# A change to a kernel

A Trainium2 kernel in raw Bass. Each change is traced through the code before it is run; then its result is given, and at the end why.

## The inputs

The reference program's inputs, by name, type and shape:

~~~text
L0_attn_x: float32 [8, 1024, 256]
L0_attn_w_down_q: float32 [128, 256]
L0_attn_w_down_kv: float32 [128, 256]
L0_attn_w_up_q: float32 [1024, 128]
L0_attn_w_up_k: float32 [1024, 128]
L0_attn_w_up_v: float32 [1024, 128]
L0_attn_w_out: float32 [256, 1024]
L0_attn_ln_scale: float32 [256]
L0_attn_ln_bias: float32 [256]
L0_ffn_gate_W: float32 [256, 8]
L0_ffn_W1: float32 [8, 256, 128]
L0_ffn_b1: float32 [8, 128]
L0_ffn_W2: float32 [8, 128, 256]
L0_ffn_b2: float32 [8, 256]
L0_ffn_Ws1: float32 [256, 128]
L0_ffn_bs1: float32 [128]
L0_ffn_Ws2: float32 [128, 256]
L0_ffn_bs2: float32 [256]
L0_ffn_route_scale: float32 []
~~~

## The kernel

This version passes the check below. Parts that the changes do not touch are left out, as marked.

~~~python
import concourse.bass as bass
from concourse import mybir
from contextlib import ExitStack
class Once:
    def __init__(self, eng):
        self.eng, self.seen = eng, {}
    def wait_ge(self, sem, value):
        if self.seen.get(sem.name, 0) < value:
            self.eng.wait_ge(sem, value)
            self.seen[sem.name] = value
class Signal:
    def __init__(self, sem, by=1, begun=0):
        self.sem, self.by, self.at, self.n = sem, by, {}, begun
    def expect(self, keys):
        for key in keys:
            self.n += self.by
            self.at[key if isinstance(key, tuple) else (key,)] = self.n
        return self
    def __call__(self, *key):
        return self.sem, self.at[key]
    def past(self, *key):
        return self.sem, self.at.get(key, 0)
class Banks:
    def __init__(self, n, uses):
        self.of = {use: i % n for i, use in enumerate(uses)}
        self.before = {use: uses[i - n] if i >= n else None for i, use in enumerate(uses)}
def macaron_kernel(nc, a, out):
    fp32, fp32r, bf16 = mybir.dt.float32, mybir.dt.float32r, mybir.dt.bfloat16
    ALU, ACT, AX = mybir.AluOpType, mybir.ActivationFunctionType, mybir.AxisListType
    NB, S, D = 8, 1024, 256
    T = S // 128
    E, H = 8, 128
    NE = E + 1
    G = 2 * E + 1
    GK = 32 + G
    GF0 = 64
    NP = 8
    GP = 2
    NPT = 6
    NAT = 4
    NH = 4
    NX = 3
    EPS = 1e-5
    SCALE = 0.125
    BIG = 3.0e38
    LAG = 3
    AHEAD = 3
    def rows(x, b):
        return x[b * S:(b + 1) * S, :].rearrange("(i p) d -> p i d", p=128)
    x1 = nc.dram_tensor("x1", [NB * S, D], fp32, kind="Internal").ap()
    x2 = nc.dram_tensor("x2", [NB * S, D], fp32, kind="Internal").ap()
    ctx = ExitStack()
    X0 = ctx.enter_context(nc.sbuf_tensor("X0", [128, T, D], fp32))
    Y0 = ctx.enter_context(nc.sbuf_tensor("Y0", [128, T, D], fp32))
    def once():
        return [("stats", i) for i in range(4)] + [("spread", 0), None, None] + [("norm", i) for i in range(4)]
    counts = {}
    def ffn(tag, src, dst, first_done, norms_after):
        with ExitStack() as local:
            def sb(name, shape, dt):
                return local.enter_context(nc.sbuf_tensor(tag + name, shape, dt))
            def sig(name, by=1):
                before = counts.get(name)
                counts[name] = now = Signal(before.sem if before else ctx.enter_context(nc.semaphore("f" + name)), by,
                                            before.n if before else 0)
                return now
# ... lines 67 to 70 left out
            GB = [sb(f"GB{i}", [128, E, 512], fp32) for i in range(2)]
# ... lines 72 to 76 left out
            XB = [X0] + [sb(f"XB{i}", [128, T, D], fp32) for i in range(1, NX)]
            XH = [sb(f"XH{i}", [128, 2, S], fp32r) for i in range(2)]
            XL = [sb(f"XL{i}", [128, 2, S], fp32r) for i in range(2)]
            ST, MV, RS = sb("ST", [128, T, 6], fp32), sb("MV", [128, T, 2], fp32), sb("RS", [128, T], fp32)
            HALF = sb("HALF", [128, T], fp32)
            EG, SC = sb("EG", [128, T * E], fp32), sb("SC", [128, T, E], fp32)
# ... lines 83 to 85 left out
            DN, WA, WB = sb("DN", [128, T], fp32), sb("WA", [128, T], fp32), sb("WB", [128, T], fp32)
            GF = sb("GF", [128, T, E], fp32)
            G2 = sb("G2", [128, T, GF0 + E], fp32r)
            GT = [sb(f"GT{i}", [GK, S], fp32r) for i in range(2)]
            GR = [sb(f"GR{i}", [GF0 + E, S], fp32) for i in range(2)]
            GD = [nc.dram_tensor(f"{tag}GD{i}", [E, S], fp32, kind="Internal").ap() for i in range(2)]
            HB = [sb(f"HB{i}", [128, 512], fp32) for i in range(NH)]
            GF32 = [sb(f"GF32{i}", [128, 512], fp32) for i in range(NH)]
            GH = [sb(f"GH{i}", [128, 512], fp32r) for i in range(NH)]
            GL = [sb(f"GL{i}", [128, 512], fp32r) for i in range(NH)]
            PO = local.enter_context(nc.psum_tensor(tag + "PO", [128, 1024], fp32))
            PS = [local.enter_context(nc.psum_tensor(f"{tag}PS{i}", [128, 512], fp32)) for i in range(2)]
            PM = [local.enter_context(nc.psum_tensor(f"{tag}PM{i}", [128, 512], fp32)) for i in range(4)]
            units = [(b, t, e) for b in range(NB) for t in range(2) for e in range(NE)]
            N = len(units)
            last_unit = {b: 18 * b + 17 for b in range(NB)}
            def prepare(b):
                normed = [s and (s[0], b, 0, s[1]) for s in once()] if b or not first_done else []
                picks = [("pick", b, i) for i in range(8)]
                return (normed + [None] + [("turn", b, t, c) for t in range(2) for c in range(2)] + [None]
                        + [("logit", b, t) for t in range(2)] + [None, ("choose", b)] + picks
                        + [None] * 4 + [("gates", b)])
            def after():
                again = [s and (s[0], NB, r, s[1]) for r in range(2) for s in once()]
                return [None] * (2 * LAG + 2) + [("next", 0), None, None] + again if norms_after else []
# ... lines 111 to 132 left out
            def named(*names):
                return [step for step in order if step[0] in names]
# ... lines 135 to 156 left out
            def gate_ready(n):
                return gated(n) if units[n][2] < E else acted(n)
            wide = Banks(3, [s for s in order if s[0] in ("turn", "up")])
            wides = PS + PM[3:]
            narrow = Banks(3, [u for s in named("logit", "choose", "gates")
                               for u in ([s] if s[0] != "gates" else [s + (0,), s + (1,)])])
            def freed(use):
                if use[0] == "turn":
                    return low(*use[1:])
                if use[0] == "up":
                    return acted(use[1])
                if use[0] == "logit":
                    return logit_out(*use[1:])
                if use[0] == "choose":
                    return sigm(use[1])
                return gate_out(use[1], use[2])
            def tensor(pe):
                def take(ring, use):
                    if ring.before[use]:
                        pe.wait_ge(*freed(ring.before[use]))
                    return ring.of[use]
                for step in order:
# ... lines 179 to 229 left out
                    elif name == "down":
# ... lines 231 to 235 left out
                        for i in range(4):
                            o, tok = PO[:, i * D:(i + 1) * D], slice(i * 128, (i + 1) * 128)
                            if n and e == 0 and i % 2 == 0:
                                before = units[n - 1]
                                pe.wait_ge(*added(before[0], before[1], i // 2))
                            pe.eng.matmul(o, GH[n % NH][:, tok], W2h[:, cols], start=e == 0 and i % 2 == 0, stop=False,
                                          skip_group_check=True)
# ... lines 243 to 246 left out
                        if e == NE - 1:
                            pe.wait_ge(*gate_out(b, 1))
                            for i in range(4):
                                tok = slice(t * 512 + i * 128, t * 512 + (i + 1) * 128)
                                pe.eng.matmul(PO[:, i * D:(i + 1) * D], GT[b % 2][:, tok], b2s[:, :], start=False,
                                              stop=True, skip_group_check=True).then_inc(biased.sem)
            def scalar(act):
                act.wait_ge(*small(5))
                act.wait_ge(*pool_w("zero"))
                act.eng.activation(gWp[:, :, 0:E], gWf[:, :].rearrange("p (c e) -> p c e", c=2), ACT.Copy).then_inc(act_w.sem)
                for step in order:
# ... lines 258 to 266 left out
                    elif name == "turn":
# ... lines 268 to 271 left out
                        act.eng.activation(XH[b % 2][:, c, t * 512:(t + 1) * 512], wides[wide.of[step]][:, :],
                                           ACT.Copy).then_inc(high.sem)
                    elif name == "logit":
                        _, b, t = step
# ... lines 276 to 279 left out
                    elif name == "choose":
                        _, b = step
                        act.wait_ge(*lined(b))
                        act.wait_ge(*picked.past(b - 1))
                        act.eng.activation(EG[:, :], PM[narrow.of[step]][:, 0:T * E], ACT.Exp, scale=-1.0).then_inc(sigm.sem)
                    elif name == "gates":
                        _, b = step
                        for t in range(2):
                            bank, sl = PM[narrow.of[step + (t,)]], slice(t * 512, (t + 1) * 512)
                            act.wait_ge(*gate_t(b, t))
                            if b > 1:
                                act.wait_ge(*biased(b - 2, 1, 3))
                                act.wait_ge(*landed[t](b - 2))
                            act.eng.activation(GR[b % 2][GF0:, sl], bank[GF0:GF0 + E, :], ACT.Copy).then_inc(gate_out.sem)
                            act.eng.activation(GT[b % 2][:, sl], bank[0:GK, :], ACT.Copy).then_inc(gate_out.sem)
                    elif name == "up":
                        n = step[1]
# ... lines 297 to 307 left out
            def vector(dve):
                def then(ins):
                    ins.then_inc(picked.sem)
                    then.done += 1
                    dve.wait_ge(picked.sem, then.done)
                then.done = picked(0)[1] - 26
                def wide_of(x):
                    return x[:, :].unsqueeze(2).broadcast_to([128, T, E])
                descending = desc[:, :].unsqueeze(1).broadcast_to([128, T, E])
                for step in order:
# ... lines 318 to 323 left out
                    elif name in ("stats", "spread", "norm"):
                        _, b, r, i = step
                        X = Y0 if r else X0 if b == NB else XB[b % NX]
# ... lines 327 to 356 left out
                    elif name == "turn":
                        _, b, t, c = step
                        sl = slice(t * 512, (t + 1) * 512)
                        dve.wait_ge(*high(b, t, c))
                        dve.eng.tensor_tensor(XL[b % 2][:, c, sl], wides[wide.of[step]][:, :], XH[b % 2][:, c, sl],
                                              ALU.subtract).then_inc(low.sem)
                    elif name == "pick":
# ... lines 364 to 371 left out
                        elif i in (1, 3):
# ... lines 373 to 376 left out
                            then(dve.eng.tensor_reduce(best[:, :], scores[:, :, :], AX.X, ALU.max, negate=False))
                            then(dve.eng.tensor_tensor(EQ[:, :, :], scores[:, :, :], wide_of(best), ALU.is_equal))
                        elif i in (2, 4):
                            hot = O1 if i == 2 else O2
                            then(dve.eng.tensor_tensor(EQ[:, :, :], EQ[:, :, :], descending, ALU.mult))
                            then(dve.eng.tensor_reduce(F1[:, :], EQ[:, :, :], AX.X, ALU.max, negate=False))
                            then(dve.eng.tensor_tensor(hot[:, :, :], EQ[:, :, :], wide_of(F1), ALU.is_equal))
                        elif i == 5:
# ... lines 385 to 421 left out
            def gpsimd(pool):
# ... lines 423 to 431 left out
                pool.eng.tensor_tensor(gWp[:, :, E:2 * E], gWf[:, :].rearrange("p (c e) -> p c e", c=2), gWp[:, :, 0:E],
                                       ALU.subtract).then_inc(pool_w.sem)
                for step in order:
                    name = step[0]
                    if name == "spread":
# ... lines 437 to 454 left out
            def sync(sp):
                def load(b):
                    sp.wait_ge(*stored[b % NX].past(b - NX))
                    sp.eng.dma_start(XB[b % NX][:, :, :], rows(src, b)).then_inc(loaded[b % NX].sem, 16)
# ... lines 459 to 465 left out
                for b in range(1, NX):
                    load(b)
                for step in order:
                    name = step[0]
                    if name == "gates":
# ... lines 471 to 504 left out
            def _(eng):
                tensor(Once(eng))
            @block.scalar
            def _(eng):
                scalar(Once(eng))
            @block.vector
            def _(eng):
                vector(Once(eng))
            @block.gpsimd
            def _(eng):
                gpsimd(Once(eng))
            @block.sync
            def _(eng):
                sync(Once(eng))
    def attention(src, dst):
        with ExitStack() as local:
            def sb(name, shape, dt):
                return local.enter_context(nc.sbuf_tensor("at" + name, shape, dt))
            def sig(name, by=1):
                return Signal(ctx.enter_context(nc.semaphore("at" + name)), by)
            WD = [sb("WDq", [128, 2 * 128], fp32), sb("WDkv", [128, 2 * 128], fp32)]
            WU = [sb("WQ", [128, S], fp32), sb("WK", [128, S], fp32)]
            WV, WO = sb("WV", [128, S], fp32), sb("WO", [128, NP * D], fp32)
            COS, SIN = sb("COS", [128, S], fp32), sb("SIN", [128, S], fp32)
            lns = sb("lns", [128, 4], fp32)
            ident, identb, ones = sb("ident", [128, 128], fp32), sb("identb", [128, 128], bf16), sb("ones", [128, 64], fp32)
            XB, Y = [X0, sb("XB1", [128, T, D], fp32)], Y0
            ST, MV, RS = sb("ST", [128, T, 6], fp32), sb("MV", [128, T, 2], fp32), sb("RS", [128, T], fp32)
            HALF = sb("HALF", [128, T], fp32)
            C = [[sb(f"CQ{i}", [128, S], fp32), sb(f"CKV{i}", [128, S], fp32)] for i in range(2)]
            HT = sb("HT", [128, 2, 512], fp32)
            U = sb("U", [128, 2, S], fp32)
            R = [sb(f"R{i}", [128, 512], fp32) for i in range(2)]
            VT = [sb(f"VT{i}", [128, 512], fp32) for i in range(2)]
            QH, QL, KH, KL = ([sb(f"{x}{i}", [128, S], fp32r) for i in range(2)] for x in ("QH", "QL", "KH", "KL"))
            SH, ONE = sb("SH", [128, S], fp32r), sb("ONE", [128, 128], fp32r)
            V = [sb(f"V{i}", [128, T, 128], fp32) for i in range(2)]
            PT = [sb(f"PT{i}", [128, 2, 512], fp32) for i in range(NPT)]
            ACC = [sb(f"ACC{t}", [128, 2, 512], fp32) for t in range(2)]
            RSUM, RQ = sb("RSUM", [128, S], fp32), sb("RQ", [128, 16], fp32)
            RD = [nc.dram_tensor(f"atRD{i}", [2, S], fp32, kind="Internal").ap() for i in range(2)]
            AT = sb("AT", [128, NAT, S], fp32)
            NM, MF = sb("NM", [128, T, 2, 2], fp32), sb("MF", [128, T, 2], fp32)
            MC = sb("MC", [128, T, 2, 64], bf16)
            PO = local.enter_context(nc.psum_tensor("atPO", [128, 512], fp32))
            PS = [local.enter_context(nc.psum_tensor(f"atPS{i}", [128, 2, 512], fp32)) for i in range(2)]
            MX = local.enter_context(nc.psum_tensor("atMX", [128, 2, 512], fp32))
            OT = local.enter_context(nc.psum_tensor("atOT", [128, 512], fp32))
            HI = [slice(0, 64), slice(64, 128)]
            NN = NB * NP
            PER = 8
            begin, early, late, end = {}, {}, {}, {}
            def at(table, m, period, *steps):
                table.setdefault(PER * (m - 1) + period, []).extend(steps)
            TURNS = [(-19, late), (-12, late), (-11, late), (-8, late), (-7, late), (-5, early), (-4, early), (-4, late)]
            for m in range(NN):
                b, p = divmod(m, NP)
                if p == 0:
                    uses = [(name, b, t, i) for t in range(2) for name in ("turn", "latent") for i in range(2)]
                    for (period, table), use in zip(TURNS, uses):
                        at(table if b else early, m, period if b else -4, use)
                    if b:
                        again = [s and (s[0], b, r, s[1]) for r in range(2) for s in once()]
                        for i, step in enumerate(again):
                            at(end, m, -38 + i * 16 // len(again), *([step] if step else []))
                at(early, m, -3, ("raise", m, 0, 0))
                at(early, m, -2, ("raise", m, 1, 0))
                at(end, m, -2, ("rotate", m, 0, 0))
                at(early, m, -1, ("raise", m, 1, 1))
                at(end, m, -1, ("rotate", m, 1, 0))
                at(early, m, 0, ("raise", m, 0, 1))
                at(end, m, 0, ("rotate", m, 1, 1))
                at(early, m, 1, ("value", m, 0))
                at(end, m, 1, ("high", m, 1), ("rotate", m, 0, 1))
                at(early, m, 2, ("value", m, 1))
                at(end, m, 2, ("high", m, 0), ("klow", m), ("qlow", m))
                for t in range(2):
                    at(begin, m, 7 + 4 * t, ("minus", m, t))
                    at(late, m, 7 + 4 * t, ("row", m, t))
                    at(late, m, 14 + 4 * t, ("sum", m, t))
                at(end, m, 18, ("invert", m))
                at(end, m, 19, ("inverse", m), ("broadcast", m))
                at(end, m, 21, ("divide", m, 0), ("divide", m, 1))
                if p % GP == GP - 1:
                    for u, (period, table) in enumerate([(24, late), (25, late), (27, early), (28, early)]):
                        at(table, m, period, ("outward", m, u))
            for i, step in enumerate([("next", 0), None, None] + [s and (s[0], NB, 0, s[1]) for s in once()]):
                at(end, NN - 4, i, *([step] if step else []))
            order = []
            for g in range(-PER * 2, PER * NN + 3 * PER):
                n, r = divmod(g, PER)
                t, pair = r // 4, (2 * (r % 4), 2 * (r % 4) + 1)
                scores = [("score", n, t, j) for j in pair] if 0 <= n < NN else []
                n1, r1 = divmod(g - 1, PER)
                attends = [("attend", n1, r1 // 4, 2 * (r1 % 4) + i) for i in range(2)] if 0 <= n1 < NN else []
                m, q = divmod(g - 3, PER)
                mosts = [("most", m + 1, q, i) for i in range(2)] if 0 <= m + 1 < NN else []
                order += begin.get(g, []) + mosts[:1] + scores + mosts[1:] + early.get(g, []) + attends
                order += [("gather",) + s[1:] for s in attends if s[3]] + late.get(g, []) + end.get(g, [])
            def events(*names):
                return [step[1:] for step in order if step[0] in names]
            SEQ = {(0, 0): 0, (1, 0): 1, (1, 1): 2, (0, 1): 3}
            LAST = {0: (1, 0), 1: (0, 1)}
            heads, halves = [(n,) for n in range(NN)], [(n, t) for n in range(NN) for t in range(2)]
            small, ups, outs = sig("w0", 16).expect(range(4)), sig("w1", 16).expect(range(4)), sig("w2", 16).expect(range(2))
            loaded = [sig(f"ld{i}", 16).expect([(b,) for b in range(i, NB, 2) if b]) for i in range(2)]
            stored = [sig(f"st{i}", 16).expect([(b,) for b in range(i, NB, 2)]) for i in range(2)]
            made = sig("made").expect(range(7))
            stats, means = (sig(x).expect([s[:2] for s in events("spread")]) for x in ("stats", "means"))
            scales = sig("scales", 2).expect([s[:2] for s in events("spread")])
            normed = sig("normed").expect([s[:2] for s in events("norm") if s[2] == 3])
            residue, fetched = sig("residue").expect([(b,) for b in range(1, NB)]), sig("fetched", 16).expect(range(1))
            turned, hidden = (sig(x).expect(events("turn")) for x in ("turned", "hidden"))
            latent, latent_out = (sig(x).expect(events("latent")) for x in ("latent", "latento"))
            raised, raw, cosine = (sig(x).expect(events("raise")) for x in ("raised", "raw", "cosine"))
            swapped = [sig(f"swap{k}", 32).expect([s for s in events("raise") if SEQ[s[1:]] % 2 == k]) for k in range(2)]
            sined, rotated = (sig(x).expect(events("rotate")) for x in ("sined", "rotated"))
            high = sig("high").expect(events("high"))
            qlow, klow = (sig(x).expect(events(x)) for x in ("qlow", "klow"))
            valued, value_out = (sig(x).expect(events("value")) for x in ("valued", "valueo"))
            most, most_out = (sig(x).expect(events("most")) for x in ("most", "mosto"))
            minus = sig("minus", 3).expect(halves)
            row, row_out = sig("row").expect(halves), sig("rowo").expect(halves)
            score, grown = (sig(x).expect(events("score")) for x in ("score", "grown"))
            attended, attend_out = sig("attended").expect(events("attend")), sig("attendo").expect(halves)
            gathered = sig("gathered").expect(events("gather"))
            summed, sum_out = sig("sum").expect(halves), sig("sumo").expect(halves)
            columns, inverse, lines = sig("columns", 32).expect(heads), sig("inverse").expect(heads), sig("lines", 32).expect(heads)
            broadcast = sig("broadcast", 32).expect(heads)
            divided = sig("divided").expect(halves)
            outward, added = (sig(x).expect(events("outward")) for x in ("outward", "added"))
            def group(n):
                return n - n % GP + GP - 1
            def earlier(n, t, j, by):
                k = (2 * n + t) * T + j - by
                return (k // T // 2, k // T % 2, k % T) if k >= 0 else None
            def swap_of(n, i, t):
                at_ = SEQ[i, t]
                before = [x for x, y in SEQ.items() if y == (at_ - 2) % 4][0]
                return at_ % 2, ((n, *before) if at_ >= 2 else (n - 1, *before) if n else None)
            others = [s for s in order if s[0] in ("turn", "latent", "raise", "value", "row", "sum", "outward")]
            other_before = dict(zip(others[1:], others))
            FREED = {"turn": hidden, "latent": latent_out, "raise": cosine, "value": value_out,
                     "row": row_out, "sum": sum_out, "outward": added}
            most_before = {s: before for before, s in zip(events("most"), events("most")[1:])}
            def tensor(pe):
                def free(use):
                    before = other_before.get(use)
                    if before:
                        pe.wait_ge(*FREED[before[0]](*before[1:]))
                for step in order:
                    name = step[0]
                    if name == "turn":
                        _, b, t, c = step
                        free(step)
                        if b:
                            pe.wait_ge(*normed(b, 1))
                        pe.wait_ge(*small(3))
                        for i in range(4):
                            ins = pe.eng.transpose(OT[:, i * 128:(i + 1) * 128],
                                                   Y[:, 4 * t + i, c * 128:(c + 1) * 128], ident[:, :])
                        ins.then_inc(turned.sem)
                    elif name == "latent":
# ... lines 668 to 672 left out
                        ins.then_inc(latent.sem)
                    elif name == "raise":
                        _, n, i, t = step
                        b, p = divmod(n, NP)
# ... lines 677 to 679 left out
                        for c in range(2):
                            ins = pe.eng.matmul(OT[HI[c], :], WU[i][:, p * 128 + 64 * c:p * 128 + 64 * c + 64],
                                                C[b % 2][i][:, t * 512:(t + 1) * 512], start=True, stop=True)
                        ins.then_inc(raised.sem)
                    elif name == "value":
                        _, n, t = step
# ... lines 686 to 688 left out
                        pe.wait_ge(*outs(1))
                        for i in range(4):
                            for c in range(2):
                                tok = (4 * t + i) * 128 + 64 * c
                                ins = pe.eng.matmul(OT[HI[c], i * 128:(i + 1) * 128], C[b % 2][1][:, tok:tok + 64],
                                                    WV[:, p * 128:(p + 1) * 128], start=True, stop=True)
                        ins.then_inc(valued.sem)
                    elif name == "most":
                        _, n, q, t = step
                        if step[1:] in most_before:
                            pe.wait_ge(*most_out(*most_before[step[1:]]))
                        pe.wait_ge(*high(n, 1))
                        pe.wait_ge(*high(n, 0))
                        for h in range(2):
                            ins = pe.eng.matmul(MX[:, h, :], QH[n % 2][HI[h], q * 128:(q + 1) * 128],
                                                KH[n % 2][HI[h], t * 512:(t + 1) * 512], start=True, stop=True)
                        ins.then_inc(most.sem)
                    elif name == "row":
                        _, n, t = step
                        free(step)
                        pe.wait_ge(*minus(n, t))
                        pe.wait_ge(*made(6))
                        for q in range(4):
                            for c in range(2):
                                ins = pe.eng.matmul(OT[HI[c], q * 128:(q + 1) * 128], MC[:, 4 * t + q, c, :],
                                                    identb[:, :], start=True, stop=True)
                        ins.then_inc(row.sem)
                    elif name == "score":
                        _, n, t, j = step
                        sl, keys = slice(t * 512, (t + 1) * 512), slice(j * 128, (j + 1) * 128)
                        bank = PS[j % 2]
                        before = earlier(n, t, j, 2)
                        if before:
                            pe.wait_ge(*grown(*before))
                        pe.wait_ge(*high(n, 1))
                        pe.wait_ge(*high(n, 0))
                        pe.wait_ge(*klow(n))
                        pe.wait_ge(*qlow(n))
                        pe.wait_ge(*row_out(n, t))
                        pairs = ((KL[n % 2][:, keys], QH), (KH[n % 2][:, keys], QL), (KH[n % 2][:, keys], QH), (ONE[:, :], None))
                        for k, (kk, qq) in enumerate(pairs):
                            q = qq[n % 2] if qq else SH
                            for h in range(2):
                                ins = pe.eng.matmul(bank[:, h, :], kk[HI[h], :], q[HI[h], sl], start=k == 0, stop=k == 3)
                        ins.then_inc(score.sem)
                    elif name == "attend":
                        _, n, t, j = step
                        pe.wait_ge(*value_out(n, j // 4))
                        if j == 0 and (n or t):
                            pe.wait_ge(*(attend_out(n, 0) if t else attend_out(n - 1, 1)))
                        pe.wait_ge(*grown(n, t, j))
                        k = (2 * n + t) * T + j
                        for h in range(2):
                            ins = pe.eng.matmul(PO[HI[h], :], V[n % 2][:, j, HI[h]], PT[k % NPT][:, h, :],
                                                start=j == 0, stop=j == T - 1)
                        ins.then_inc(attended.sem)
                    elif name == "sum":
# ... lines 746 to 749 left out
                        for h in range(2):
                            ins = pe.eng.matmul(OT[HI[h], :], ones[:, :], ACC[t][:, h, :], start=True, stop=True)
                        ins.then_inc(summed.sem)
                    elif name == "outward":
# ... lines 754 to 758 left out
                        for i in range(2):
                            for q in range(GP):
                                for c in range(2):
                                    tok = (2 * u + i) * 128 + 64 * c
                                    ins = pe.eng.matmul(OT[HI[c], i * D:(i + 1) * D], AT[:, (n - GP + 1 + q) % NAT, tok:tok + 64],
                                                        WO[:, (p - GP + 1 + q) * D:(p - GP + 2 + q) * D],
                                                        start=q == 0, stop=q == GP - 1)
                        ins.then_inc(outward.sem)
            def scalar(act):
                for step in order:
                    name = step[0]
                    if name == "turn":
# ... lines 771 to 775 left out
                        act.eng.activation(HT[:, c, :], OT[:, :], ACT.Identity,
                                           scale=lns[:, c:c + 1], bias=lns[:, 2 + c:3 + c]).then_inc(hidden.sem)
                    elif name == "latent":
                        _, b, t, i = step
# ... lines 780 to 782 left out
                        act.eng.activation(C[b % 2][i][:, t * 512:(t + 1) * 512], OT[:, :], ACT.Copy).then_inc(latent_out.sem)
                    elif name == "raise":
                        _, n, i, t = step
                        k, before = swap_of(n, i, t)
                        act.wait_ge(*raised(n, i, t))
                        if before:
                            act.wait_ge(*swapped[k](*before))
                        act.eng.activation(R[k][:, :], OT[:, :], ACT.Copy).then_inc(raw.sem)
                    elif name == "high":
                        _, n, i = step
                        act.wait_ge(*rotated(n, i, 0))
                        act.wait_ge(*rotated(n, i, 1))
                        act.wait_ge(*score.past(n - 2, 1, T - 1))
                        act.eng.activation((KH if i else QH)[n % 2][:, :], U[:, i, :], ACT.Copy).then_inc(high.sem)
                    elif name == "value":
                        _, n, t = step
# ... lines 799 to 802 left out
                    elif name == "row":
                        _, n, t = step
                        act.wait_ge(*row(n, t))
                        act.wait_ge(*score.past(n - 1, t, T - 1))
                        act.eng.activation(SH[:, t * 512:(t + 1) * 512], OT[:, :], ACT.Copy).then_inc(row_out.sem)
                    elif name == "score":
                        _, n, t, j = step
                        act.wait_ge(*score(n, t, j))
                        before = earlier(n, t, j, NPT)
                        if before:
                            act.wait_ge(*attended(*before))
                            act.wait_ge(*gathered(before[0], before[1], max(before[2], 1)))
                        k = (2 * n + t) * T + j
                        act.eng.activation(PT[k % NPT][:, :, :], PS[j % 2][:, :, :], ACT.Exp, scale=SCALE).then_inc(grown.sem)
                    elif name == "attend":
                        _, n, t, j = step
                        if j == T - 1:
                            act.wait_ge(*attended(n, t, j))
                            if n >= NAT:
                                act.wait_ge(*outward(group(n - NAT), 3))
                            act.eng.activation(AT[:, n % NAT, t * 512:(t + 1) * 512], PO[:, :], ACT.Copy).then_inc(attend_out.sem)
                    elif name == "sum":
                        _, n, t = step
# ... lines 826 to 828 left out
            def vector(dve):
                for step in order:
                    name = step[0]
                    if name in ("stats", "spread", "norm"):
                        _, b, r, i = step
                        X = Y if r else X0 if b == NB else XB[b % 2]
# ... lines 835 to 850 left out
                            dve.wait_ge(*(residue(b) if r else turned(b - 1, 1, 1)))
                            for k in (2 * i, 2 * i + 1):
                                ins = dve.eng.tensor_scalar(Y[:, k, :], X[:, k, :], MV[:, k, 0:1], RS[:, k:k + 1],
                                                            ALU.subtract, ALU.mult)
                            if i == 3:
                                ins.then_inc(normed.sem)
                    elif name == "raise":
                        _, n, i, t = step
                        sl = slice(t * 512, (t + 1) * 512)
                        dve.wait_ge(*raw(n, i, t))
                        dve.wait_ge(*ups(3))
                        dve.wait_ge(*high.past(n - 1, i))
                        dve.wait_ge(*(klow if i else qlow).past(n - 1))
                        dve.eng.tensor_tensor(U[:, i, sl], OT[:, :], COS[:, sl], ALU.mult).then_inc(cosine.sem)
                    elif name == "rotate":
                        _, n, i, t = step
                        sl = slice(t * 512, (t + 1) * 512)
                        k, before = swap_of(n, i, t)
                        dve.wait_ge(*swapped[k](n, i, t))
                        dve.eng.tensor_tensor(VT[k][:, :], VT[k][:, :], SIN[:, sl], ALU.mult).then_inc(sined.sem)
                        dve.wait_ge(*sined(n, i, t))
                        dve.wait_ge(*cosine(n, i, t))
                        dve.eng.tensor_tensor(U[:, i, sl], U[:, i, sl], VT[k][:, :], ALU.add).then_inc(rotated.sem)
                    elif name == "qlow":
                        _, n = step
                        dve.wait_ge(*high(n, 0))
                        dve.wait_ge(*score.past(n - 2, 1, T - 1))
                        dve.eng.tensor_tensor(QL[n % 2][:, :], U[:, 0, :], QH[n % 2][:, :], ALU.subtract).then_inc(qlow.sem)
                    elif name == "most":
                        _, n, q, t = step
                        dve.wait_ge(*most(n, q, t))
                        dve.wait_ge(*minus.past(n - 1, q // 4))
                        dve.eng.tensor_reduce(NM[:, q, t, :], MX[:, :, :], AX.X, ALU.max, negate=True).then_inc(most_out.sem)
                    elif name == "minus":
                        _, n, t = step
                        some = slice(4 * t, 4 * t + 4)
                        dve.wait_ge(*most_out(n, 4 * t + 3, 1))
                        dve.wait_ge(*row.past(n - 1, t))
                        dve.wait_ge(*made(6))
                        dve.eng.tensor_tensor(MF[:, some, :], NM[:, some, 0, :], NM[:, some, 1, :], ALU.min).then_inc(minus.sem)
                        dve.wait_ge(minus.sem, minus(n, t)[1] - 2)
                        dve.eng.tensor_copy(MC[:, some, :, 0], MF[:, some, :]).then_inc(minus.sem)
# ... lines 893 to 914 left out
            def gpsimd(pool):
# ... lines 916 to 926 left out
                for step in order:
                    name = step[0]
                    if name == "spread":
# ... lines 930 to 934 left out
                        if r:
                            X = XB[b % 2]
                            pool.wait_ge(*normed(b, 0))
                            pool.eng.tensor_tensor(X[:, :, :], X[:, :, :], Y[:, :, :], ALU.add).then_inc(residue.sem)
                    elif name == "klow":
                        _, n = step
                        pool.wait_ge(*high(n, 1))
                        pool.wait_ge(*score.past(n - 2, 1, T - 1))
                        pool.eng.tensor_tensor(KL[n % 2][:, :], U[:, 1, :], KH[n % 2][:, :], ALU.subtract).then_inc(klow.sem)
                    elif name == "gather":
                        _, n, t, j = step
                        k = (2 * n + t) * T + j
                        pool.wait_ge(*grown(n, t, j))
                        pool.wait_ge(*summed.past(n - 1, t))
                        if j > 1:
                            pool.wait_ge(*gathered(n, t, j - 1))
                        begun = PT[(k - 1) % NPT] if j == 1 else ACC[t]
                        pool.eng.tensor_tensor(ACC[t][:, :, :], begun[:, :, :], PT[k % NPT][:, :, :], ALU.add).then_inc(gathered.sem)
            def sync(sp):
                def load(b):
                    sp.wait_ge(*stored[b % 2].past(b - 2))
                    sp.eng.dma_start(XB[b % 2][:, :, :], rows(src, b)).then_inc(loaded[b % 2].sem, 16)
# ... lines 957 to 962 left out
                load(1)
                for step in order:
                    name = step[0]
                    if name == "raise":
                        _, n, i, t = step
                        k, before = swap_of(n, i, t)
                        sp.wait_ge(*raw(n, i, t))
                        if before:
                            sp.wait_ge(*rotated(*before))
                        for x in range(2):
                            sp.eng.dma_start(VT[k][1 - x:128:2, :], R[k][x:128:2, :]).then_inc(swapped[k].sem, 16)
                    elif name == "invert":
                        _, n = step
                        sp.wait_ge(*sum_out(n, 1))
                        for h in range(2):
                            line = RSUM[64 * h:64 * h + 1, :].rearrange("o (p i) -> o p i", i=16)
                            sp.eng.dma_start(RQ[HI[h], :], line).then_inc(columns.sem, 16)
                    elif name == "inverse":
                        _, n = step
                        sp.wait_ge(*inverse(n))
                        sp.wait_ge(*broadcast.past(n - 2))
                        for h in range(2):
                            line = RD[n % 2][h:h + 1, :].rearrange("o (p i) -> (o p) i", i=16)
                            sp.eng.dma_start(line, RQ[HI[h], :]).then_inc(lines.sem, 16)
                    elif name == "broadcast":
                        _, n = step
                        sp.wait_ge(*lines(n))
                        for h in range(2):
                            sp.eng.dma_start(RSUM[HI[h], :], RD[n % 2][h:h + 1, :].broadcast_to([64, S])).then_inc(broadcast.sem, 16)
                    elif name == "outward":
                        _, n, u = step
# ... lines 994 to 1005 left out
            launch(tensor, scalar, vector, gpsimd, sync)
    ffn("f1", a["x"], x1, False, True)
    attention(x1, x2)
    ffn("f2", x2, out, True, False)
def _tables(np):
    inv = 1.0 / 10000.0 ** (np.arange(0, 64, 2, dtype=np.float32) / 64)
    freqs = np.outer(np.arange(1024, dtype=np.float32), inv)
    cos = np.concatenate([np.cos(freqs), np.cos(freqs)], -1)[:, ::2]
    sin = np.concatenate([np.sin(freqs), np.sin(freqs)], -1)[:, ::2]
    dim = np.arange(128) % 64 // 2
    sign = np.where(np.arange(128) % 2 == 0, -1.0, 1.0).astype(np.float32)
    return cos[:, dim].T.astype(np.float32), (sin[:, dim].T * sign[:, None]).astype(np.float32)
def kernel(**inputs):
    import numpy as np
# ... lines 1020 to 1027 left out
    def chunks(w):
        return w.reshape(-1, 128, w.shape[1]).transpose(1, 0, 2).reshape(128, -1)
    w1 = np.concatenate([f["W1"], f["Ws1"][None]])
    w2 = np.concatenate([f["W2"], f["Ws2"][None]])
# ... lines 1032 to 1056 left out
    for name, x in arrays.items():
        x = np.ascontiguousarray(x)
        maps["in_" + name] = x
        args[name] = nc.dram_tensor("in_" + name, x.shape, _mybir.dt.from_np(x.dtype), kind="ExternalInput").ap()
    out = nc.dram_tensor("out_0", (8192, 256), _mybir.dt.float32, kind="ExternalOutput").ap()
# ... lines 1062 to 1065 left out
~~~

## The check

Each version is built for the chip and then run in the instruction-level simulator with its race detector on. The run must end, and the outputs must be finite and agree with the reference within bounds. A version can fail by a data race, a semaphore race, a deadlock, NaN or inf, wrong values, a read of memory that it has not written, or a refusal by the build. The simulator fills memory that was never written with NaN and refuses most reads of bytes that still belong to an earlier tile. The race detector takes semaphore waits and drains, with what follows from them, as order. Queue order serves between TensorE's matmuls and transposes, except in the row-tile case below; on another engine it does not order a compute instruction's write after an earlier compute instruction's read, whatever the distance. It also counts as data races, when nothing orders them, two engines on one PSUM bank and 32-partition quadrant, reads included; two matmuls from different row tiles of one tiling mode into one bank and quadrant; and two Pool instructions in which different Q7 cores both read or both write the same 16 partitions, the cores being counted from each operand's start partition. A wait on an engine's compute instruction covers its earlier compute instructions. Most reads of SBUF or PSUM bytes last written under another tensor's name are refused, padding included.

## Change 1, to the kernel above

~~~diff
--- before.py
+++ after.py
@@ -547,8 +547,7 @@
             NM, MF = sb("NM", [128, T, 2, 2], fp32), sb("MF", [128, T, 2], fp32)
             MC = sb("MC", [128, T, 2, 64], bf16)
             PO = local.enter_context(nc.psum_tensor("atPO", [128, 512], fp32))
-            PS = [local.enter_context(nc.psum_tensor(f"atPS{i}", [128, 2, 512], fp32)) for i in range(2)]
-            MX = local.enter_context(nc.psum_tensor("atMX", [128, 2, 512], fp32))
+            PS = [local.enter_context(nc.psum_tensor(f"atPS{i}", [128, 2, 512], fp32)) for i in range(3)]
             OT = local.enter_context(nc.psum_tensor("atOT", [128, 512], fp32))
             HI = [slice(0, 64), slice(64, 128)]
             NN = NB * NP
@@ -556,28 +555,25 @@
             begin, early, late, end = {}, {}, {}, {}
             def at(table, m, period, *steps):
                 table.setdefault(PER * (m - 1) + period, []).extend(steps)
-            TURNS = [(-19, late), (-12, late), (-11, late), (-8, late), (-7, late), (-5, early), (-4, early), (-4, late)]
+            TURNS = [(-20, late), (-19, late), (-12, late), (-11, late), (-8, early), (-8, late), (-7, late), (-5, early)]
             for m in range(NN):
                 b, p = divmod(m, NP)
                 if p == 0:
                     uses = [(name, b, t, i) for t in range(2) for name in ("turn", "latent") for i in range(2)]
                     for (period, table), use in zip(TURNS, uses):
-                        at(table if b else early, m, period if b else -4, use)
+                        at(table if b else early, m, period if b else -5, use)
                     if b:
                         again = [s and (s[0], b, r, s[1]) for r in range(2) for s in once()]
                         for i, step in enumerate(again):
-                            at(end, m, -38 + i * 16 // len(again), *([step] if step else []))
-                at(early, m, -3, ("raise", m, 0, 0))
-                at(early, m, -2, ("raise", m, 1, 0))
-                at(end, m, -2, ("rotate", m, 0, 0))
-                at(early, m, -1, ("raise", m, 1, 1))
-                at(end, m, -1, ("rotate", m, 1, 0))
-                at(early, m, 0, ("raise", m, 0, 1))
-                at(end, m, 0, ("rotate", m, 1, 1))
+                            at(end, m, -40 + i * 16 // len(again), *([step] if step else []))
+                for k, (i, t) in enumerate(((0, 0), (1, 0), (1, 1), (0, 1))):
+                    at(early, m, k - 4, ("raise", m, i, t))
+                    at(end, m, k - 3, ("rotate", m, i, t))
+                at(end, m, 0, ("high", m, 1))
+                at(end, m, 1, ("high", m, 0), ("klow", m))
                 at(early, m, 1, ("value", m, 0))
-                at(end, m, 1, ("high", m, 1), ("rotate", m, 0, 1))
                 at(early, m, 2, ("value", m, 1))
-                at(end, m, 2, ("high", m, 0), ("klow", m), ("qlow", m))
+                at(end, m, 2, ("qlow", m))
                 for t in range(2):
                     at(begin, m, 7 + 4 * t, ("minus", m, t))
                     at(late, m, 7 + 4 * t, ("row", m, t))
@@ -586,7 +582,7 @@
                 at(end, m, 19, ("inverse", m), ("broadcast", m))
                 at(end, m, 21, ("divide", m, 0), ("divide", m, 1))
                 if p % GP == GP - 1:
-                    for u, (period, table) in enumerate([(24, late), (25, late), (27, early), (28, early)]):
+                    for u, (period, table) in enumerate([(24, early), (24, late), (25, late), (27, early)]):
                         at(table, m, period, ("outward", m, u))
             for i, step in enumerate([("next", 0), None, None] + [s and (s[0], NB, 0, s[1]) for s in once()]):
                 at(end, NN - 4, i, *([step] if step else []))
@@ -599,7 +595,7 @@
                 attends = [("attend", n1, r1 // 4, 2 * (r1 % 4) + i) for i in range(2)] if 0 <= n1 < NN else []
                 m, q = divmod(g - 3, PER)
                 mosts = [("most", m + 1, q, i) for i in range(2)] if 0 <= m + 1 < NN else []
-                order += begin.get(g, []) + mosts[:1] + scores + mosts[1:] + early.get(g, []) + attends
+                order += begin.get(g, []) + scores + mosts + early.get(g, []) + attends
                 order += [("gather",) + s[1:] for s in attends if s[3]] + late.get(g, []) + end.get(g, [])
             def events(*names):
                 return [step[1:] for step in order if step[0] in names]
@@ -646,12 +642,19 @@
             other_before = dict(zip(others[1:], others))
             FREED = {"turn": hidden, "latent": latent_out, "raise": cosine, "value": value_out,
                      "row": row_out, "sum": sum_out, "outward": added}
-            most_before = {s: before for before, s in zip(events("most"), events("most")[1:])}
+            ring = Banks(3, [s for s in order if s[0] in ("score", "most")])
             def tensor(pe):
                 def free(use):
                     before = other_before.get(use)
                     if before:
                         pe.wait_ge(*FREED[before[0]](*before[1:]))
+                        if before[0] == "raise":
+                            pe.wait_ge(*raw(*before[1:]))
+                def take(use):
+                    before = ring.before[use]
+                    if before:
+                        pe.wait_ge(*(grown if before[0] == "score" else most_out)(*before[1:]))
+                    return PS[ring.of[use]]
                 for step in order:
                     name = step[0]
                     if name == "turn":
@@ -695,12 +698,11 @@
                         ins.then_inc(valued.sem)
                     elif name == "most":
                         _, n, q, t = step
-                        if step[1:] in most_before:
-                            pe.wait_ge(*most_out(*most_before[step[1:]]))
+                        bank = take(step)
                         pe.wait_ge(*high(n, 1))
                         pe.wait_ge(*high(n, 0))
                         for h in range(2):
-                            ins = pe.eng.matmul(MX[:, h, :], QH[n % 2][HI[h], q * 128:(q + 1) * 128],
+                            ins = pe.eng.matmul(bank[:, h, :], QH[n % 2][HI[h], q * 128:(q + 1) * 128],
                                                 KH[n % 2][HI[h], t * 512:(t + 1) * 512], start=True, stop=True)
                         ins.then_inc(most.sem)
                     elif name == "row":
@@ -716,10 +718,7 @@
                     elif name == "score":
                         _, n, t, j = step
                         sl, keys = slice(t * 512, (t + 1) * 512), slice(j * 128, (j + 1) * 128)
-                        bank = PS[j % 2]
-                        before = earlier(n, t, j, 2)
-                        if before:
-                            pe.wait_ge(*grown(*before))
+                        bank = take(step)
                         pe.wait_ge(*high(n, 1))
                         pe.wait_ge(*high(n, 0))
                         pe.wait_ge(*klow(n))
@@ -813,7 +812,7 @@
                             act.wait_ge(*attended(*before))
                             act.wait_ge(*gathered(before[0], before[1], max(before[2], 1)))
                         k = (2 * n + t) * T + j
-                        act.eng.activation(PT[k % NPT][:, :, :], PS[j % 2][:, :, :], ACT.Exp, scale=SCALE).then_inc(grown.sem)
+                        act.eng.activation(PT[k % NPT][:, :, :], PS[ring.of[step]][:, :, :], ACT.Exp, scale=SCALE).then_inc(grown.sem)
                     elif name == "attend":
                         _, n, t, j = step
                         if j == T - 1:
@@ -857,7 +856,7 @@
                     elif name == "raise":
                         _, n, i, t = step
                         sl = slice(t * 512, (t + 1) * 512)
-                        dve.wait_ge(*raw(n, i, t))
+                        dve.wait_ge(*raised(n, i, t))
                         dve.wait_ge(*ups(3))
                         dve.wait_ge(*high.past(n - 1, i))
                         dve.wait_ge(*(klow if i else qlow).past(n - 1))
@@ -880,7 +879,7 @@
                         _, n, q, t = step
                         dve.wait_ge(*most(n, q, t))
                         dve.wait_ge(*minus.past(n - 1, q // 4))
-                        dve.eng.tensor_reduce(NM[:, q, t, :], MX[:, :, :], AX.X, ALU.max, negate=True).then_inc(most_out.sem)
+                        dve.eng.tensor_reduce(NM[:, q, t, :], PS[ring.of[step]][:, :, :], AX.X, ALU.max, negate=True).then_inc(most_out.sem)
                     elif name == "minus":
                         _, n, t = step
                         some = slice(4 * t, 4 * t + 4)
~~~

### Trace

1. The diff, hunk by hunk.
 - PSUM: `MX` goes and `PS` grows from 2 to 3 tensors of `[128, 2, 512]` fp32.
 - `TURNS` gets new periods, and block 0 uses -5 instead of -4. The `again` steps start at -40 instead of -38.
 - `raise` runs at -4..-1 and `rotate` at -3..0. `high` 1 is at 0, `high` 0 and `klow` are at 1, and `qlow` is at 2.
 - `outward` runs at 24, 24, 25, 27.
 - The order becomes `scores + mosts` instead of the interleaved form.
 - `most_before` is replaced by `ring = Banks(3, ...)`. `free` adds a wait on `raw` behind a raise, and `take` is new.
 - PE `most` and `score` take their bank from `take(step)`. ACT `score` and DVE `most` read `PS[ring.of[step]]`.
 - DVE `raise` waits on `raised` instead of `raw`.

2. PSUM space. `PO` is 2 KiB per partition, `PS` is 3 x 4096 B = 12 KiB, and `OT` is 2 KiB. The sum is 16384 B, exactly 8 banks. Before it was 2 + 8 + 4 + 2 = 16 KiB as well. Each half `bank[:, h, :]` is 512 fp32, which is one bank, so the matmul limit holds. The layout fits.

3. Ring slots. Does every reader use the writer's slot? PE writes `PS[ring.of[use]]`. ACT's exp reads `PS[ring.of[step]]` with the same `("score", n, t, j)` tuple, and DVE's reduce reads with the same `("most", n, q, t)` tuple. The first mosts come at g = -5, from `divmod(g - 3, PER)` = (-1, 0): most(0,0,0) takes slot 0, most(0,0,1) slot 1 and most(0,1,0) slot 2. Then most(0,1,1) takes slot 0 again, with `ring.before` = most(0,0,0), and PE waits on `most_out(0,0,0)`. For a middle trip at g = 8, two scores and two mosts advance the ring by 4, and each waits for the use three places back, on `grown` or `most_out` by kind. The last uses are scores only, each waiting on `grown`. Each slot has one reader per use, so the reuse is closed by `pe.wait_ge(*(grown if before[0] == "score" else most_out)(*before[1:]))`.

4. Could ACT and DVE meet on a `PS` bank? A slot holds either a score, read by ACT, or a most, read by DVE. PE refills it only after that reader's increment, and the other engine waits for PE's new `most` or `score`. These accesses form a chain.

5. Is there a cycle in the new schedule, at the head of kernel n = 0? With m = 0, `at` adds PER * (m - 1) = -8. Block 0's turns and latents come at g = -13, inside the range that begins at -16. The raises are at -12, -11, -10, -9 and the rotates at -11, -10, -9, -8. At g = -8 end, `rotate(0,0,1)` is appended before `high(0,1)`. `high(0,1)` needs rotates (1,0) and (1,1), at -10 and -9. `high(0,0)` at -7 needs (0,0) and (0,1), at -11 and -8. The first most at -5 follows both highs. `minus(0,0)` at -1 begin needs most(0,3,1), from g = -2. `row(0,0)` is late at -1, and score(0,0,0) is at g = 0. `minus(0,1)` at 3 begin follows most(0,7,1) at g = 2, and score t = 1 starts at g = 4. No cycle appears.

6. Middle trip for `U`. raise(m+1) starts at g = 8m - 4. DVE waits there for `high.past(m, i)`, scheduled at 8m - 8 and 8m - 7, and for `klow` at 8m - 7 or `qlow` at 8m - 6. All stand earlier in the order. The swap buffers also hold: raise number 2 at period -2 needs the transfer of raise 0, whose rotate is at -3 end.

7. Can a most's wait on `grown` hang through `PT`? An exp for k waits on `attended` and `gathered` for k - 6. That score is three groups older and is attended two groups before the present one, so it precedes the present one on PE. The queue moves on.

8. Turns of block b > 0. `again` has 22 entries, the last at -40 + 21 * 16 // 22 = -40 + 15 = -25, before the first turn at -20. The eight uses keep their order, since (24, early) and (24, late), like (-8, early) and (-8, late), are processed in that sequence. For `outward`, `divide` at 21 precedes 24. Parts of the divide, latent and outward bodies are left out, and nothing further is claimed about them.

9. Now `OT` during a raise. PE writes both halves `OT[HI[c], :]`, partitions 0-127 of a single bank, and the second matmul increments `raised`. ACT then runs `act.wait_ge(*raised(n, i, t))`, possibly a `swapped` wait, and `act.eng.activation(R[k][:, :], OT[:, :], ACT.Copy)`. DVE used to run after `raw(n, i, t)`, which that activation increments. The question is what orders the two reads now that DVE has `dve.wait_ge(*raised(n, i, t))`.

10. Trip one, (0,0,0): `raised` = 1. `swap_of` gives SEQ 0, so k = 0, and with n = 0 `before` is None. ACT starts once `raised` >= 1. DVE waits for `raised` >= 1, for `ups(3)` (a weight load), and for `high.past(-1, 0)` and `qlow.past(-1)`, both 0. It then issues `tensor_tensor(U[:, i, sl], OT[:, :], COS[:, sl], ALU.mult)`. None of these waits follows from ACT's activation for this raise, and ACT waits for neither `cosine` nor anything after it. So the reads are unordered in both directions.

11. Do later trips differ? For (0,1,1), SEQ 2, ACT also waits for `swapped[0](0,0,0)`, an earlier transfer. DVE still has no wait reaching the current `raw`. At n = 63 the `high.past` and `klow`/`qlow` waits concern n = 62. `U` and `R` are distinct outputs, so only the reads of `OT` meet.

12. Does read against read count? The Trainium skill's PSUM page says two different engines on one bank and 32-partition quadrant at once raise `PSUM_COLLISION`, ScalarE read with VectorE read included, and may return wrong data. Both operands cover all four quadrants of `OT`'s one bank. The check counts reads too. The added `raw` wait in `free` only keeps PE's next write to `OT` behind ACT's read. It does not separate ACT from DVE.

13. Does `rotate` still have its data? DVE waits on `swapped[k](n, i, t)`, whose transfer waits on `raw`, and on `cosine`. That is sound.

14. Weighing. Space, ring slots, schedule and operand legality all close. One fault remains: on each of the raises, ACT and DVE read the `OT` bank with no order between them, because `raw` became `raised`. It is met at the first raise of the attention phase, regardless of timing, and no hang or refusal was found before it. The forecast is a data race in the form of a PSUM bank conflict.

Verdict before the run: it fails with a data race (chance of passing: 3 in 100).

### Result

The version failed with a data race.

~~~text
PsumBankConflict: PSUM bank conflict (core 0): DVE READ(atOT) and the earlier Activation READ(atOT) both use PSUM bank 7, partitions 0-31, and nothing orders them: the earlier instruction is Activation instruction #389 and engine DVE is only synchronized with Activation instructions through #388.
Prior Instruction I-26790 : ACT Activation wait:S[atraised]>=1 out=[dt.float32@atR0_set:[[512, 128], [1, 512]]] in=[dt.float32@atOT_set:[[512, 128], [1, 512]], 0, 1, 0] func=ActivationFunctionType.Copy  update:S[atraw]++1
Current Instruction I-32619 : DVE TensorTensor wait:S[atw1]>=64 out=[dt.float32@atU_set:[[2048, 128], [1, 512]]] in=[dt.float32@atOT_set:[[512, 128], [1, 512]], dt.float32@atCOS_set:[[1024, 128], [1, 512]]] op=AluOpType.mult  update:S[atcosine]++1
~~~

## Trying a fix

Steps 9 to 12 found this fault: the `Activation READ(atOT)`, #389 on `S[atraised]>=1`, updates `atraw`, while DVE's read in bank 7 is synchronized only through #388. The DVE `raise` must wait on `raw` again, which orders the readers and implies `raised`.

~~~diff
--- before.py
+++ after.py
@@ -857,5 +857,5 @@
                         _, n, i, t = step
                         sl = slice(t * 512, (t + 1) * 512)
-                        dve.wait_ge(*raised(n, i, t))
+                        dve.wait_ge(*raw(n, i, t))
                         dve.wait_ge(*ups(3))
                         dve.wait_ge(*high.past(n - 1, i))
~~~

With `raw(n, i, t)` awaited, ACT's copy of `OT` finishes before DVE's multiply begins on every raise. No counter or PSUM size changes, and the extra wait in `free` stays but becomes redundant. ACT's `raw` depends on an earlier swap whose own waits stand earlier in `order`, so no cycle appears. The three-slot ring and the new periods also close on the printed lines. The remaining risk is a left-out `latent`, `divide` or `outward` wait that the first conflict hid. Chance of passing: 89 in 100.

The patched version passed the check.

The run confirms that DVE waiting on `raw` ends the conflict and that no left-out wait hid a second fault; the patched version was not run on a chip. The patch cures the fault and gives up the overlap of the two `OT` reads. "must wait on `raw` again" is too strong: ACT's copy could wait on `cosine` instead, with the `raw` wait in `free` then needed. With this patch that wait is redundant.

## Why change 1 failed

The deciding rule is that two engines on one PSUM bank and quadrant need an order, reads included. It comes from the check, the message and the PSUM page. Before the change, DVE's wait on `raw` protected these lines, since ACT's copy increments it.

A chip would be harmed where the reads overlap: the PSUM page measured ScalarE-read with VectorE-read raising `PSUM_COLLISION` and returning wrong data. This kernel was not run on a chip.

The trace in hindsight. The forecast before the first run was right. Steps 9 and 10 decided it, by following `raised` to both readers and finding no wait from DVE to the current `raw`, and step 12 rightly counted read against read. The numbers recount: the PSUM total is 16384 B, the last `again` step is at -25, and the first raise is at g = -12. Step 3 is loose about the tail: of the ten scores after the last most (g = 507 to 511), the second and third follow a most in the ring and wait on `most_out`, and only the others wait on `grown`; the ring is closed all the same. Step 7 is loose in one case: where score k - 6 has j = 0 there is no gather for it, and the exp waits on the gather of j = 1, which is in the same group, so its conclusion stands. Step 8 left the divide, latent and outward bodies open because their lines are left out. The patched version keeps the three-slot ring and the new schedule and passes, which settles those doubts for the simulator only.

To carry over. When a wait on another reader's completion is replaced by a wait on the producer, check whether both readers use the same PSUM bank and quadrant on different engines; two reads there still need an order.
